# A change to a kernel

A Trainium2 kernel in raw Bass. Each change is traced through the code before it is run; then its result is given, and at the end why.

## The inputs

From the reference program:

~~~python
kernel_name = 'mk_early_fusion_d1_tok_img512_r4_4e34ba'
~~~

The reference program's inputs, by name, type and shape:

~~~text
x: float32 [8, 518, 518, 3]
txt: float32 [8, 77, 128]
L0_tok_conv_w: float32 [16, 16, 15, 128]
L0_tok_conv_b: float32 [128]
L0_tok_gamma: float32 [128]
L0_tok_beta: float32 [128]
L0_tok_dense_w: float32 [128, 128]
L0_tok_dense_b: float32 [128]
L0_attn_W_in: float32 [128, 1536]
L0_attn_b_in: float32 [1536]
L0_attn_W_out: float32 [512, 128]
L0_attn_b_out: float32 [128]
L0_ffn_pos_w: float32 [128, 1, 3]
L0_ffn_pos_b: float32 [128]
L0_ffn_qkv_w: float32 [384, 128]
L0_ffn_qkv_b: float32 [384]
L0_ffn_wo_w: float32 [128, 128]
L0_ffn_wo_b: float32 [128]
~~~

## The kernel

This version passes the check below. Parts that the changes do not touch are left out, as marked.

~~~python
from contextlib import ExitStack
import concourse.bass as bass
from concourse import mybir
B, IMG, CH = 8, 518, 3
P, D = 16, 128
G = (IMG - P) // P + 1
TXT = 77
L = G * G + TXT
NT = (L + 127) // 128
NPT = G * G // 128
LP = NT * 128
LAST = L - (NT - 1) * 128
U = P + 2
UV = U * CH
KU = 2 * UV
NK = U // 2
HA, DK = 8, 64
NP = HA // 2
HF, DF = 8, 16
TOK_EPS, EPS = 1e-3, 1e-5
NEG = -3.0e38
# ... lines 22 to 35 left out
def fill(name, c):
    n = FILLS.index(name)
    return n % 2, c * PER_CYCLE[n % 2] + n // 2
STEPS = 2 * NT
TILES = {2 + (NT - 1) * hh + max(i - 1, 0): [] for hh in range(2) for i in range(NT)}
for _hh in range(2):
    for _i in range(NT):
        TILES[2 + (NT - 1) * _hh + max(_i - 1, 0)].append(NT * _hh + _i)
NB = len(TILES)
HALF = 512
MAIN = 2 * HALF
TAIL = L - MAIN
def blocks(step):
# ... lines 49 to 103 stand in the diff
    ALU = mybir.AluOpType
    ACT = mybir.ActivationFunctionType
    AX = mybir.AxisListType
    ctx = ExitStack()
    with ctx:
        def sb(name, shape, dt=f32):
            return ctx.enter_context(nc.sbuf_tensor(name, shape, dt))
        def sem(name):
            return ctx.enter_context(nc.semaphore(name))
# ... lines 113 to 129 left out
        Wp = sb("Wp", [D, 3, 2, DK])
        O = sb("O", [128, NT, HA, DK])
        stack = sb("stack", [128, 2, HF, LP], bf16)
        qk = sb("qk", [128, 3, LP])
# ... lines 134 to 137 left out
        xT = sb("xT", [128, LP])
        xpT = sb("xpT", [128, LP])
# ... lines 140 to 146 stand in the diff
        st = sb("st", [128, NT, 6])
        mv = sb("mv", [128, NT, 2])
# ... lines 149 to 155 left out
        top = sb("top", [128, 3, 16])
        negtop = sb("negtop", [128, 3])
# ... lines 158 to 170 left out
        logit_ps = ctx.enter_context(nc.psum_tensor("logit_ps", [128, 3 * HALF], f32))
        causal_ps = ctx.enter_context(nc.psum_tensor("causal_ps", [128, 4 * HALF], f32))
        out_ps = ctx.enter_context(nc.psum_tensor("out_ps", [128, HALF], f32))
        ring = [logit_ps, causal_ps]
        score_ps = causal_ps[:, 0:MAIN]
        turn_ps = [causal_ps[:, MAIN + HALF * i:MAIN + HALF * i + HALF] for i in (0, 1)]
        causal_sums = out_ps[:, 0:2 * DK]
        sparse_sums = out_ps[:, 2 * DK:2 * DK + NT * (DF + 1)].rearrange("p (t e) -> p t e", t=NT)
# ... lines 179 to 201 left out
        score_done = sem("score_done")
        score_free = sem("score_free")
        rowmax = sem("rowmax")
        turn_done = sem("turn_done")
        turn_free = sem("turn_free")
        sum_done = sem("sum_done")
        sum_free = sem("sum_free")
# ... lines 209 to 214 left out
        logit_free = sem("logit_free")
        top8 = sem("top8")
# ... lines 217 to 223 stand in the diff
        frecip = sem("frecip")
        out2_done = sem("out2_done")
        out2_free = sem("out2_free")
        stored = sem("stored")
        held_v = sem("held_v")
        held_g = sem("held_g")
# ... lines 230 to 232 left out
            buf, n = fill(name, c)
            eng.wait_ge(ring_free[buf], n + 2)
# ... lines 235 to 243 stand in the diff
        conv_v = conv_w.rearrange("h w c d -> w c h d")
        FIRST_LOADS, ALL_LOADS = 17, 19
# ... lines 246 to 248 left out
        def _(sp):
# ... lines 250 to 265 left out
            for s, (du, dv) in enumerate(SHIFTS):
                for par in range(2):
                    ph0 = (par - du) % 2
                    t0 = (ph0 + du) // 2
                    for c in range(CH):
                        first = par * UV + dv * CH + c
# ... lines 272 to 300 left out
            def cycle(c, first, last):
# ... lines 302 to 315 left out
                for a, which in enumerate((Q_PARTS, K_PARTS)):
                    for r, s in enumerate(which):
                        sp.dma_start(stack[DF * r:DF * r + DF, a, :, :],
                                     scratch[a, s].rearrange("(h d) t -> d h t", h=HF)).then_inc(stacked, 16)
# ... lines 320 to 325 left out
            sp.wait_ge(stored, B * 32 + 16)
        @block.gpsimd
        def _(pool):
            nc.gpsimd.memset(stage[:, 0:5 * NK * D], 0.0).then_inc(zeroed, 1)
            nc.gpsimd.memset(ident[:, :], 0.0).then_inc(held_g, 1)
            nc.gpsimd.memset(mask_b[:, :], 0.0).then_inc(held_g, 1)
            nc.gpsimd.memset(X[0:32, 0, 0:UV], 0.0).then_inc(held_g, 1)
            nc.gpsimd.memset(H[:, NT - 1, :], 0.0).then_inc(h_free, 1)
            nc.gpsimd.memset(xpT[:, L:LP], 0.0).then_inc(held_g, 1)
            nc.gpsimd.memset(Vf[:, :, :, DF:DF + 1], 1.0).then_inc(held_g, 1)
            pool.wait_ge(held_g, 5)
            nc.gpsimd.affine_select(out=ident[:, :], in_=ident[:, :], compare_op=ALU.not_equal, fill=1.0,
                                    base=0, pattern=[[-1, 128]], channel_multiplier=1).then_inc(consts, 1)
            nc.gpsimd.affine_select(out=mask_b[:, :], in_=mask_b[:, :], compare_op=ALU.is_ge, fill=MASK,
                                    base=0, pattern=[[-1, 128]], channel_multiplier=1).then_inc(consts, 1)
            pool.wait_ge(consts, 2)
            nc.gpsimd.tensor_copy(ident_b[:, :], ident[:, :]).then_inc(consts, 1)
            pool.wait_ge(fold_loaded, 16 * 30)
            nc.gpsimd.tensor_tensor(Wf[0:KU], fold[0:KU, 0], fold[0:KU, 1], ALU.add).then_inc(setup_g, 1)
# ... lines 345 to 354 stand in the diff
                    for r in range(4):
# ... lines 356 to 372 stand in the diff
            return ring[buf], ring_done[buf]
        def chunks(start, width):
# ... lines 375 to 377 left out
        def _(pe):
            def transposes(dst, src_of, n, rows=128):
                for t in range(n):
                    last = nc.tensor.transpose(dst[0:rows, 128 * t:128 * t + 128], src_of(t), ident[:, :])
# ... lines 382 to 385 left out
            for q in range(NP):
# ... lines 387 to 401 left out
            def tokens(c):
                for name in tok_order():
                    kind, i = name
                    acc, done = fill_wait(pe, name, c)
# ... lines 406 to 408 left out
                    elif kind == "Y":
# ... lines 410 to 413 left out
                        last.then_inc(done, 1)
                    elif kind == "ZT":
                        pe.wait_ge(z_ready, c + 1)
                        transposes(acc, lambda t: X1[:, t, :], NPT).then_inc(done, 1)
                    else:
# ... lines 419 to 422 left out
                        last.then_inc(done, 1)
                acc, done = fill_wait(pe, "X1T", c)
                pe.wait_ge(x1_ready, c + 1)
                transposes(acc, lambda t: X1[:, t, :], NT).then_inc(done, 1)
                wait_copied(pe, "X1T", c)
                pe.sem_inc(held_pe, 1)
            def turn(base, n, srcs, ptlen=None):
                pe.wait_ge(turn_free, base + (n + 1))
                bank = turn_ps[n % 2]
                for j, src in enumerate(srcs):
                    w = src.shape[-1]
                    last = nc.tensor.transpose(bank[0:w, 128 * j:128 * j + 128], src, ident[:, :])
# ... lines 435 to 464 stand in the diff
                        for c0, c1 in chunks(0, L):
                            last = nc.tensor.matmul(logit_ps[:, c0:c1], stack[:, 0, h, 128 * i:128 * i + 128],
                                                    stack[:, 1, h, c0:c1], start=True, stop=True)
                        last.then_inc(logit_done, 1)
                    elif event in ("proj_q", "proj_k"):
                        s = int(event == "proj_k")
                        if s == 0:
                            pe.wait_ge(wp_loaded, c * (NP * 48) + (p * 48 + 48))
                        pe.wait_ge(score_free, score_number(c, p, s) + 1)
                        w = Wp[:, s, :, :].rearrange("c h d -> c (h d)")
                        for c0, c1 in chunks(0, MAIN):
                            last = nc.tensor.matmul(score_ps[:, c0:c1], w, xT[:, c0:c1], start=True, stop=True)
                        last.then_inc(score_done, 1)
                    elif event == "proj_v":
                        pe.wait_ge(score_free, score_number(c, p, 2) + 1)
                        w = Wp[:, 2, :, :].rearrange("c h d -> c (h d)")
                        for t in range(NPT):
                            last = nc.tensor.matmul(score_ps[:, 128 * t:128 * t + 128],
# ... lines 483 to 489 stand in the diff
                            last = nc.tensor.matmul(turn_ps[g % 2][:, 128 * s:128 * s + 128], w, xT[:, MAIN:LP],
                                                    start=True, stop=True)
                        last.then_inc(turn_done, 1)
                        pe.wait_ge(turn_free, base + (g + 2))
                        w = Wp[:, 2, :, :].rearrange("c h d -> c (h d)")
                        nc.tensor.matmul(turn_ps[(g + 1) % 2][:, 0:128], xT[:, MAIN:LP], w, start=True, stop=True
                                         ).then_inc(turn_done, 1)
# ... lines 497 to 510 stand in the diff
                                nc.tensor.matmul(bank[:, 0:TAIL], ident_b[:, :], mask_b[:, 0:TAIL],
                                                 start=False, stop=True).then_inc(turn_done, 1)
                            width = min(128 * (i + 1), MAIN)
                            for c0, c1 in chunks(HALF * j, width):
                                diagonal = i < NT - 1 and c1 == HALF * j + width
                                last = nc.tensor.matmul(score_ps[:, c0:c1], q,
                                                        qk[rows, 1, c0 - HALF * j:c1 - HALF * j],
# ... lines 518 to 520 left out
                            if i < NT - 1:
                                d0 = HALF * j + 128 * i
# ... lines 523 to 558 stand in the diff
                pe.wait_ge(out2_free, (c - 1) * 2 + 2)
                for t in range(NT):
# ... lines 561 to 563 left out
            def projections(c, first):
                pe.wait_ge(sum_free, c * (NP * NB) + (NP * NB + 1))
                if not first:
                    pe.wait_ge(out2_free, (c - 1) * 2 + 3)
                for f in range(NT // 3):
                    acc, done = fill_wait(pe, ("OT", f), c)
                    transposes(acc, lambda t: Oflat[:, 128 * (12 * f + t):128 * (12 * f + t) + 128], 12
                               ).then_inc(done, 1)
                acc, done = fill_wait(pe, "RES", c)
# ... lines 573 to 579 left out
                last.then_inc(done, 1)
                acc, done = fill_wait(pe, "X2T", c)
                pe.wait_ge(x2_ready, c + 1)
                transposes(acc, lambda t: X1[:, t, :], NT).then_inc(done, 1)
                pe.wait_ge(pos_v, c * 3 + 3)
                for s, name in enumerate(("FQ", "FK")):
                    acc, done = fill_wait(pe, name, c)
                    for c0, c1 in chunks(0, LP):
                        last = nc.tensor.matmul(acc[:, c0:c1], WT[:, s, :], xpT[:, c0:c1], start=True, stop=True)
                    last.then_inc(done, 1)
                acc, done = fill_wait(pe, "FV", c)
# ... lines 591 to 593 left out
                last.then_inc(done, 1)
            def sparse_inputs(c):
# ... lines 596 to 618 stand in the diff
            def taken(name, c):
                buf, n = fill(name, c)
                act.wait_ge(ring_done[buf], n + 1)
                return ring[buf], ring_free[buf]
            def seed(c, k, n):
# ... lines 624 to 626 left out
                nc.scalar.activation(rstd[:, 0:n], rstd[:, 0:n], ACT.Exp, scale=-0.5).then_inc(seeded, 1)
            def tokens(c):
                for i in range(NPT):
                    acc, free = taken(("XT", i), c)
                    nc.scalar.copy(XT[0:KU, i % 2, 0:128 * NK], acc[0:KU, 0:128 * NK]).then_inc(free, 1)
                seed(c, 0, NPT)
                acc, free = taken(("ZT", 0), c)
                nc.scalar.copy(xT[:, 0:128 * NPT], acc[:, 0:128 * NPT]).then_inc(free, 1)
# ... lines 635 to 692 stand in the diff
                            nc.scalar.activation(PB[:, MAIN:L], tail[:, :], ACT.Exp, bias=negmax[:, s, 0:1],
                                                 scale=1.0, accum_out=rowsum[:, s, 1:2])
                        for j, t in enumerate(TILES[n]):
                            o, width = HALF * j, min(128 * (t % NT + 1), MAIN)
                            last = nc.scalar.activation(PB[:, o:o + width], score_ps[:, o:o + width], ACT.Exp,
# ... lines 698 to 726 stand in the diff
            def projections(c):
                for f in range(NT // 3):
                    acc, free = taken(("OT", f), c)
                    nc.scalar.copy(OTs[:, 1536 * f:1536 * f + 1536], acc[:, 0:1536]).then_inc(free, 1)
                seed(c, 2, NT)
                acc, free = taken("X2T", c)
                nc.scalar.copy(xT[:, :], acc[:, 0:LP]).then_inc(free, 1)
                for s, name in enumerate(("FQ", "FK")):
                    acc, free = taken(name, c)
                    scale = D ** -0.5 if s == 0 else 1.0
                    nc.scalar.activation(qkf[:, s, :], acc[:, 0:LP], ACT.Identity, bias=fqkv[:, s:s + 1],
                                         scale=scale)
                    nc.scalar.activation(parts[:, s, 0, :], acc[:, 0:LP], ACT.Identity, bias=fqkv[:, s:s + 1],
                                         scale=scale).then_inc(free, 1)
                acc, free = taken("FV", c)
# ... lines 742 to 762 stand in the diff
            def taken(name, c):
                buf, n = fill(name, c)
# ... lines 765 to 770 left out
            for q in range(NP):
# ... lines 772 to 774 left out
            nc.vector.tensor_scalar(gW[:, :], dW[:, :], cols[:, 0:1], None, ALU.mult).then_inc(setup_v, 1)
            nc.vector.tensor_scalar(bqkv[:, :, 0], bqkv[:, :, 0], DK ** -0.5, None, ALU.mult).then_inc(setup_v, 1)
            nc.vector.tensor_scalar(fqkv[:, 0:1], fqkv[:, 0:1], D ** -0.5, None, ALU.mult).then_inc(setup_v, 1)
# ... lines 778 to 787 left out
            def layernorm(src, dst, n, eps, c, k, ready):
                base = 7 * k
# ... lines 790 to 802 left out
                nc.vector.tensor_tensor(w, w, y, ALU.mult).then_inc(ln_v, 1)
                dve.wait_ge(ln_v, c * 21 + (base + 5))
                nc.vector.tensor_scalar(w, w, -0.5, 1.5, ALU.mult, ALU.add).then_inc(ln_v, 1)
                dve.wait_ge(ln_v, c * 21 + (base + 6))
                nc.vector.tensor_tensor(y, y, w, ALU.mult).then_inc(ln_v, 1)
                dve.wait_ge(ln_v, c * 21 + (base + 7))
# ... lines 809 to 812 left out
            def tokens(c):
# ... lines 814 to 825 left out
                dve.wait_ge(x1_ready, c + 1)
                nc.vector.tensor_tensor(H[:, :, :], H[:, :, :], X1[:, :, :], ALU.add).then_inc(res_v, 1)
# ... lines 828 to 837 stand in the diff
                def wait_step():
# ... lines 839 to 848 stand in the diff
                                                       ALU.min)
                    else:
                        for j, t in enumerate(TILES[n]):
                            o, width = HALF * j, 128 * (t % NT + 1)
                            last = nc.vector.reduce_max(negmax[:, s, j:j + 1], score_ps[:, o:o + width], AX.X,
# ... lines 854 to 875 stand in the diff
                        hold(dve, logit_done, T + 1, held_v)
# ... lines 877 to 903 stand in the diff
                dve.wait_ge(frecip, (c - 1) * HF + (h + 1))
                nc.vector.tensor_tensor(Oc[:, :, :].rearrange("p t (h d) -> p t h d", h=HF)[:, :, h, :],
                                        sparse_sums[:, :, 0:DF], rden[:, :].unsqueeze(2).broadcast_to((128, NT, DF)),
                                        ALU.mult).then_inc(head_free, 1)
            def output(c):
                normalise(c, HF - 1)
# ... lines 910 to 912 left out
                nc.vector.tensor_tensor(OUTB[:, :, :].rearrange("p t d -> p (t d)"), ring[1][:, 0:LP],
                                        H1[:, :, :].rearrange("p t d -> p (t d)"), ALU.add).then_inc(out2_free, 1)
            def projections(c):
                acc, free = taken("RES", c)
                dve.wait_ge(res_v, c * 2 + 2)
                nc.vector.tensor_tensor(H1[:, :, :].rearrange("p t d -> p (t d)"), acc[:, 0:LP],
# ... lines 919 to 924 left out
                nc.vector.tensor_scalar(xpT[:, 0:L], xT[:, 0:L], posw1[:, :], cols[:, 5:6], ALU.mult, ALU.add
                                        ).then_inc(pos_v, 1)
                dve.wait_ge(pos_v, c * 3 + 1)
                nc.vector.scalar_tensor_tensor(xpT[:, 1:L], xT[:, 0:L - 1], cols[:, 2:3], xpT[:, 1:L],
                                               ALU.mult, ALU.add).then_inc(pos_v, 1)
                dve.wait_ge(pos_v, c * 3 + 2)
                nc.vector.scalar_tensor_tensor(xpT[:, 0:L - 1], xT[:, 1:L], cols[:, 4:5], xpT[:, 0:L - 1],
                                               ALU.mult, ALU.add).then_inc(pos_v, 1)
                for a, name in enumerate(("FQ", "FK")):
                    wait_copied(dve, name, c)
                    nc.vector.tensor_tensor(qkf[:, a, :], qkf[:, a, :], parts[:, a, 0, :], ALU.subtract
# ... lines 936 to 938 left out
                    dve.wait_ge(split_v, c * 6 + (3 * a + 2))
# ... lines 940 to 958 stand in the diff
        "L0_ffn_pos_b", "L0_ffn_qkv_w", "L0_ffn_qkv_b", "L0_ffn_wo_w", "L0_ffn_wo_b"]
def kernel(**inputs):
# ... lines 961 to 965 left out
    for name in _INS:
        a = np.ascontiguousarray(inputs[name])
        arrays[f"in_{name}"] = a
        args.append(nc.dram_tensor(f"in_{name}", a.shape, mybir.dt.from_np(a.dtype), kind="ExternalInput").ap())
    args.append(nc.dram_tensor("out_0", (B, L, D), mybir.dt.float32, kind="ExternalOutput").ap())
# ... lines 971 to 973 left out
~~~

## The check

Each version is built for the chip and then run in the instruction-level simulator with its race detector on. The run must end, and the outputs must be finite and agree with the reference within bounds. A version can fail by a data race, a semaphore race, a deadlock, NaN or inf, wrong values, a read of memory that it has not written, or a refusal by the build. The simulator fills memory that was never written with NaN and refuses most reads of bytes that still belong to an earlier tile. The race detector takes semaphore waits and drains, with what follows from them, as order. Queue order serves between TensorE's matmuls and transposes, except in the row-tile case below; on another engine it does not order a compute instruction's write after an earlier compute instruction's read, whatever the distance. It also counts as data races, when nothing orders them, two engines on one PSUM bank and 32-partition quadrant, reads included; two matmuls from different row tiles of one tiling mode into one bank and quadrant; and two Pool instructions in which different Q7 cores both read or both write the same 16 partitions, the cores being counted from each operand's start partition. A wait on an engine's compute instruction covers its earlier compute instructions. Most reads of SBUF or PSUM bytes last written under another tensor's name are refused, padding included.

## Change 1, to the kernel above

~~~diff
--- before.py
+++ after.py
@@ -49,55 +49,57 @@
     return [(t, k, HALF * j + 128 * k) for j, t in enumerate(TILES[step]) for k in range(t % NT + 1)]
 def fours(items):
     return [items[g:g + 4] for g in range(0, len(items), 4)]
-def round_events(sparse, causal, first):
-    ev = []
-    for n in range(STEPS):
-        if sparse:
-            ev.append(("logits", n))
-        if causal and n == 0:
-            ev.append(("proj_q", 0))
-        if causal and n == 1:
-            ev.append(("proj_v", 0))
-        if causal and n - 1 in TILES:
-            ev.append(("turn_causal", n - 1))
-        if causal and n in TILES:
-            ev.append(("scores", n))
-        if causal and n - 1 in TILES:
-            ev.append(("sum_causal", n - 1))
-        if sparse and (n >= 2 or not first):
-            ev.append(("weigh", n - 2))
-        if causal and n == 0:
-            ev.append(("proj_k", 0))
-        if causal and n == 1:
-            ev.append(("proj_last", 0))
-    if causal:
-        ev += [("turn_causal", STEPS - 1), ("sum_causal", STEPS - 1)]
-    return ev
-def count_groups(event, arg):
-    if event == "turn_causal":
-        return len(fours(blocks(arg)))
+WG = fours(range(NT))
+def step_events(n, sparse, causal, carried_sparse, carried_causal):
+    w = [("turn_sparse", n - 2, j) for j in range(len(WG))]
+    sw = [("sum_sparse", n - 2, j) for j in range(len(WG))]
+    if not (sparse if n >= 2 else carried_sparse):
+        w = sw = [None] * len(WG)
+    c, sc = [], []
+    if (causal and n - 1 in TILES) or (carried_causal and n == 0):
+        count = len(fours(blocks((n - 1) % STEPS)))
+        c = [("turn_causal", n - 1, j) for j in range(count)]
+        sc = [("sum_causal", n - 1, j) for j in range(count)]
+    c += [None] * (3 - len(c))
+    sc += [None] * (3 - len(sc))
+    ev = [("logits", n, 0) if sparse else None, w[0], w[1], sw[0], c[0],
+          ("proj_q", 0, 0) if causal and n == 0 else None,
+          ("proj_v", 0, 0) if causal and n == 1 else None,
+          ("scores", n, 0) if causal and n in TILES else None,
+          ("exp_all", n, 0) if sparse else None,
+          c[1], sw[1], sc[0], w[2], c[2], sw[2], sc[1], sc[2],
+          ("proj_k", 0, 0) if causal and n == 0 else None,
+          ("proj_last", 0, 0) if causal and n == 1 else None,
+          ("exp_causal", n, 0) if causal and n in TILES else None]
+    return [e for e in ev if e]
+def count_groups(event, n):
     if event == "scores":
-        return int(TILES[arg][0] % NT == NT - 1)
-    return {"weigh": len(fours(range(NT))), "proj_last": 2}.get(event, 0)
-def number_groups(sparse, causal, first):
-    at, n = {}, 0
-    for event, arg in round_events(sparse, causal, first):
-        at[event, arg] = n
-        n += count_groups(event, arg)
-    return at, n
-WEIGH = count_groups("weigh", 0)
-CAUSAL_GROUPS = number_groups(False, True, False)[1]
-SPARSE_GROUPS = number_groups(True, False, False)[1]
-assert CAUSAL_GROUPS % 2 == 0 and SPARSE_GROUPS % 2 == 0 and WEIGH * 2 % 2 == 0
-def groups_before(c, p, first):
-    per_round = CAUSAL_GROUPS + SPARSE_GROUPS
-    if isinstance(c, int) and c == 0:
-        return p * CAUSAL_GROUPS
-    own = SPARSE_GROUPS if isinstance(c, int) and c == B else per_round
-    done = NP * CAUSAL_GROUPS + (c - 1) * (NP * per_round)
-    return done if first else done + (p * own - 2 * WEIGH)
-def key_groups(n):
-    return [(g, min(g + 4, n)) for g in range(0, n, 4)]
+        return int(TILES[n][0] % NT == NT - 1)
+    return {"turn_causal": 1, "turn_sparse": 1, "proj_last": 2}.get(event, 0)
+def number_groups(start, steps, *kind):
+    at = {}
+    for n in range(steps):
+        for event in step_events(n, *kind):
+            at[event] = start
+            start += count_groups(*event[:2])
+    return at, start
+def round_groups(sparse, causal):
+    return (number_groups(0, STEPS, sparse, causal, False, False)[1],
+            number_groups(0, STEPS, sparse, causal, sparse, causal)[1])
+def groups_before(c, p):
+    own = round_groups(c != 0 if isinstance(c, int) else True, c != B if isinstance(c, int) else True)[1]
+    full, alone = round_groups(True, True)[1], round_groups(False, True)[1]
+    assert full % 2 == 0 and alone % 2 == 0 and own % 2 == 0
+    before = 0 if isinstance(c, int) and c == 0 else (c - 1) * (NP * full) + NP * alone
+    return before if isinstance(p, int) and p == 0 else before + (p - 1) * own
+def plan(c, p, sparse, causal, carried):
+    first = round_groups(sparse, causal)[0]
+    kind = (sparse, causal, sparse and carried, causal and carried)
+    steps = STEPS
+    if isinstance(p, int) and p == NP:
+        kind, steps = (False, False, sparse, causal), 2
+    at, _end = number_groups(first if carried else 0, steps, *kind)
+    return steps, kind, at, groups_before(c, p)
 def build(nc, x, txt, conv_w, conv_b, gamma, beta, dense_w, dense_b, W_in, b_in, W_out, b_out,
           pos_w, pos_b, qkv_w, qkv_b, wo_w, wo_b, out):
     f32, bf16 = mybir.dt.float32, mybir.dt.bfloat16
@@ -140,7 +142,6 @@
         Vf = sb("Vf", [128, NT, HF, DF + 1])
         A = sb("A", [128, 3, L])
         E1 = sb("E1", [128, 2, LP])
-        E2 = sb("E2", [128, L])
         PB = sb("PB", [128, LP])
         tail = sb("tail", [128, TAIL])
         PT = sb("PT", [128, 2, NT * 128])
@@ -217,7 +218,7 @@
         cut8 = sem("cut8")
         top16 = sem("top16")
         cut16 = sem("cut16")
-        rest = sem("rest")
+        marked = sem("marked")
         chosen = sem("chosen")
         weighed = sem("weighed")
         head_free = sem("head_free")
@@ -235,9 +236,13 @@
         def score_number(c, p, n):
             return c * (NP * (3 + NB)) + (p * (3 + NB) + n)
         def causal_step(c, p, step):
-            return c * (NP * NB) + (p * NB + (step - 2))
+            return c * (NP * NB) + (p * NB + (step - 2 if step >= 0 else step))
+        def step_scores(c, p, step):
+            return c * (NP * (3 + NB)) + (p * (3 + NB) + (step + 1 if step >= 0 else step))
         def sparse_tile(c, p, n):
             return (c - 1) * (HF * NT) + (p * STEPS + n)
+        def sums_read(m):
+            return m - 2 if m - 2 in TILES or m < 2 else -1
         def hold(eng, s, value, counter):
             eng.wait_ge(s, value)
             eng.sem_inc(counter, 1)
@@ -345,10 +350,10 @@
             for s in range(2, 5):
                 pool.wait_ge(setup_g, s - 1)
                 nc.gpsimd.tensor_tensor(Wf[0:KU], Wf[0:KU], fold[0:KU, s], ALU.add).then_inc(setup_g, 1)
-            pool.sem_inc(chosen, 1)
+            pool.sem_inc(chosen, 2)
             def halos(c):
                 if not (isinstance(c, int) and c == 0):
-                    hold(pool, chosen, (c - 1) * (HF * NT) + 1, held_g)
+                    hold(pool, chosen, (c - 1) * (HF * NT) + 2, held_g)
                 for i in range(NPT):
                     each = 96 if i == 0 else 64
                     hold(pool, x_loaded[i], c * each + each, held_g)
@@ -356,17 +361,21 @@
                         halo = X[32 * r:32 * r + 1, i, :].rearrange("p (u e) -> p u e", u=U)[:, 0:U, 0:CH]
                         last = nc.gpsimd.memset(halo, 0.0)
                     last.then_inc(x_ready, 1)
-            def differences(c):
+            def weights(c):
                 with pool.Fori(0, HF * NT // 6) as g:
                     for k in range(6):
-                        pool.wait_ge(rest, (c - 1) * (HF * NT) + (g * 6 + (k + 1)))
-                        nc.gpsimd.tensor_tensor(A[:, k % 3, :], E1[:, k % 2, 0:L], E2[:, :], ALU.subtract
+                        hold(pool, cut16, (c - 1) * (HF * NT) + (g * 6 + (k + 1)), held_g)
+                        nc.gpsimd.tensor_scalar(A[:, k % 3, :], A[:, k % 3, :], NEG, None, ALU.is_equal
+                                                ).then_inc(marked, 1)
+                        pool.wait_ge(logit_free, (c - 1) * (HF * NT) + (g * 6 + (k + 2)))
+                        hold(pool, marked, (c - 1) * (HF * NT) + (g * 6 + (k + 1)), held_g)
+                        nc.gpsimd.tensor_tensor(A[:, k % 3, :], A[:, k % 3, :], E1[:, k % 2, 0:L], ALU.mult
                                                 ).then_inc(chosen, 1)
             halos(0)
             with pool.Fori(1, B) as c:
                 halos(c)
-                differences(c)
-            differences(B)
+                weights(c)
+            weights(B)
         def fill_wait(pe, name, c):
             buf, n = fill(name, c)
             pe.wait_ge(ring_free[buf], n + 1)
@@ -435,30 +444,13 @@
                 last.then_inc(turn_done, 1)
             def copied(base, n):
                 pe.wait_ge(turn_free, base + (n + 3))
-            def weigh(c, p, n, base, g0):
-                i, h = n % NT, 2 * p + n // NT
-                pe.wait_ge(chosen, sparse_tile(c, p, n) + 2)
-                def group(j):
-                    turn(base, g0 + j, [A[:, n % 3, 128 * k:min(128 * k + 128, L)] for k in fours(range(NT))[j]])
-                def sums(j):
-                    copied(base, g0 + j)
-                    for k in fours(range(NT))[j]:
-                        rows = LAST if k == NT - 1 else 128
-                        last = nc.tensor.matmul(sparse_sums[:, i, :], PT[0:rows, 0, 128 * k:128 * k + 128],
-                                                Vf[0:rows, k, h, :], start=(k == 0), stop=(k == NT - 1))
-                    return last
-                group(0)
-                group(1)
-                if i == 0:
-                    pe.wait_ge(head_free, (c - 1) * HF + (2 * p + (n // NT + 1)))
-                sums(0)
-                group(2)
-                sums(1)
-                sums(2).then_inc(weighed, 1)
-            def a_round(c, p, sparse, causal, first):
-                at, _n = number_groups(sparse, causal, first)
-                base = groups_before(c, p, first)
-                for event, n in round_events(sparse, causal, first):
+            def a_round(c, p, sparse, causal, carried):
+                steps, kind, at, base = plan(c, p, sparse, causal, carried)
+                for m in range(steps):
+                    for key in step_events(m, *kind):
+                        tensor_event(c, p, m, key, sparse, causal, at, base)
+            def tensor_event(c, p, m, key, sparse, causal, at, base):
+                    event, n, j = key
                     if event == "logits":
                         pe.wait_ge(logit_free, sparse_tile(c, p, n) + 1)
                         h, i = 2 * p + n // NT, n % NT
@@ -483,7 +475,7 @@
                                                     xT[:, 128 * t:128 * t + 128], w, start=True, stop=True)
                         last.then_inc(score_done, 1)
                     elif event == "proj_last":
-                        g = at[event, n]
+                        g = at[key]
                         pe.wait_ge(turn_free, base + (g + 1))
                         for s in range(2):
                             w = Wp[:, s, :, :].rearrange("c h d -> c (h d)")
@@ -497,14 +489,14 @@
                     elif event == "scores":
                         order = n - 2
                         if order == 0:
-                            copied(base, at["proj_last", 0] + 1)
+                            copied(base, at["proj_last", 0, 0] + 1)
                         pe.wait_ge(score_free, score_number(c, p, 3 + order) + 1)
                         for j, t in enumerate(TILES[n]):
                             hh, i = divmod(t, NT)
                             rows = slice(DK * hh, DK * hh + DK)
                             q = qk[rows, 0, 128 * i:128 * i + 128]
                             if i == NT - 1:
-                                g = at[event, n]
+                                g = at[key]
                                 pe.wait_ge(turn_free, base + (g + 1))
                                 bank = turn_ps[g % 2]
                                 nc.tensor.matmul(bank[:, 0:TAIL], q, qk[rows, 1, MAIN:L], start=True, stop=False)
@@ -523,36 +515,43 @@
                                 last = nc.tensor.matmul(score_ps[:, d0:d0 + 128], ident_b[:, :], mask_b[:, :],
                                                         start=False, stop=True)
                         last.then_inc(score_done, 1)
+                    elif event == "turn_sparse":
+                        if j == 0:
+                            pe.wait_ge(chosen, sparse_tile(c, p, n) + 3)
+                        turn(base, at[key], [A[:, n % 3, 128 * k:min(128 * k + 128, L)] for k in WG[j]])
+                    elif event == "sum_sparse":
+                        i, h = n % NT, 2 * p + n // NT
+                        if j == 0 and causal:
+                            pe.wait_ge(sum_free, causal_step(c, p, sums_read(m)) + 2)
+                        if j == 0 and i == 0:
+                            pe.wait_ge(head_free, (c - 1) * HF + (2 * p + (n // NT + 1)))
+                        copied(base, at["turn_sparse", n, j])
+                        for k in WG[j]:
+                            rows = LAST if k == NT - 1 else 128
+                            last = nc.tensor.matmul(sparse_sums[:, i, :], PT[0:rows, 0, 128 * k:128 * k + 128],
+                                                    Vf[0:rows, k, h, :], start=(k == 0), stop=(k == NT - 1))
+                        if j == len(WG) - 1:
+                            last.then_inc(weighed, 1)
                     elif event == "turn_causal":
-                        pe.wait_ge(score_free, score_number(c, p, 3 + n - 2) + 2)
-                        for j, four in enumerate(fours(blocks(n))):
-                            turn(base, at[event, n] + j,
-                                 [PB[:, o:o + (LAST if k == NT - 1 else 128)] for _t, k, o in four])
+                        if j == 0:
+                            pe.wait_ge(score_free, score_number(c, p, 3 + n - 2) + 2)
+                        turn(base, at[key], [PB[:, o:o + (LAST if k == NT - 1 else 128)]
+                                             for _t, k, o in fours(blocks(n % STEPS))[j]])
                     elif event == "sum_causal":
-                        pe.wait_ge(sum_free, causal_step(c, p, n) + 1)
-                        if sparse and n == NT + 1:
-                            pe.wait_ge(head_free, (c - 1) * HF + (2 * p + 2))
-                        copied(base, at["turn_causal", n] + len(fours(blocks(n))) - 1)
-                        for q, (t, k, _o) in enumerate(blocks(n)):
+                        if j == 0:
+                            pe.wait_ge(sum_free, causal_step(c, p, n) + 1)
+                        copied(base, at["turn_causal", n, j])
+                        groups = fours(blocks(n % STEPS))
+                        for q, (t, k, _o) in enumerate(groups[j]):
                             hh, i = divmod(t, NT)
-                            j = TILES[n].index(t)
+                            o = DK * TILES[n % STEPS].index(t)
                             rows = LAST if k == NT - 1 else 128
-                            last = nc.tensor.matmul(causal_sums[:, DK * j:DK * j + DK],
-                                                    PT[0:rows, 1, 128 * q:128 * q + 128],
+                            last = nc.tensor.matmul(causal_sums[:, o:o + DK],
+                                                    PT[0:rows, 1, 512 * j + 128 * q:512 * j + 128 * q + 128],
                                                     Vp[0:rows, k, DK * hh:DK * hh + DK],
                                                     start=(k == 0), stop=(k == i))
-                        last.then_inc(sum_done, 1)
-                    else:
-                        if causal:
-                            before = n + 1 if n >= 1 else 1
-                            pe.wait_ge(sum_free, causal_step(c, p, before) + 2)
-                        weigh(c, p, n, base, at[event, n])
-            def sparse_tail(c, causal):
-                base = groups_before(c, NP, False)
-                if causal:
-                    pe.wait_ge(sum_free, c * (NP * NB) + (NP * NB + 1))
-                for j, n in enumerate((-2, -1)):
-                    weigh(c, NP, n, base, WEIGH * j)
+                        if j == len(groups) - 1:
+                            last.then_inc(sum_done, 1)
             def output(c):
                 pe.wait_ge(head_free, (c - 1) * HF + (HF + 1))
                 transposes(ring[0], lambda t: Oc[:, t, :], NT).then_inc(out2_done, 1)
@@ -596,23 +595,25 @@
                 pe.wait_ge(stacked, (c - 1) * 256 + 256)
                 wait_copied(pe, "FV", c - 1)
             tokens(0)
-            with pe.Fori(0, NP) as p:
-                a_round(0, p, False, True, False)
+            a_round(0, 0, False, True, False)
+            with pe.Fori(1, NP) as p:
+                a_round(0, p, False, True, True)
+            a_round(0, NP, False, True, True)
             projections(0, True)
             with pe.Fori(1, B) as c:
                 tokens(c)
                 sparse_inputs(c)
-                a_round(c, 0, True, True, True)
+                a_round(c, 0, True, True, False)
                 with pe.Fori(1, NP) as p:
-                    a_round(c, p, True, True, False)
-                sparse_tail(c, True)
+                    a_round(c, p, True, True, True)
+                a_round(c, NP, True, True, True)
                 output(c)
                 projections(c, False)
             sparse_inputs(B)
-            a_round(B, 0, True, False, True)
+            a_round(B, 0, True, False, False)
             with pe.Fori(1, NP) as p:
-                a_round(B, p, True, False, False)
-            sparse_tail(B, False)
+                a_round(B, p, True, False, True)
+            a_round(B, NP, True, False, True)
             output(B)
         @block.scalar
         def _(act):
@@ -635,58 +636,55 @@
                 seed(c, 1, NT)
                 acc, free = taken("X1T", c)
                 nc.scalar.copy(xT[:, :], acc[:, 0:LP]).then_inc(free, 1)
-            def copy_turned(slot, q0, n, last_rows=False):
-                full = n - last_rows
-                bank = copy_turned.bank
+            def copy_turned(bank, slot, q0, tiles):
+                short = tiles[-1] == NT - 1
+                full = len(tiles) - short
                 if full:
                     last = nc.scalar.copy(PT[:, slot, 128 * q0:128 * (q0 + full)], bank[:, 0:128 * full])
-                if last_rows:
+                if short:
                     o = 128 * (q0 + full)
                     last = nc.scalar.copy(PT[0:LAST, slot, o:o + 128], bank[0:LAST, 128 * full:128 * full + 128])
                 last.then_inc(turn_free, 1)
-            def a_round(c, p, sparse, causal, first):
-                at, _n = number_groups(sparse, causal, first)
-                base = groups_before(c, p, first)
+            def a_round(c, p, sparse, causal, carried):
+                steps, kind, at, base = plan(c, p, sparse, causal, carried)
                 def turned(g):
                     act.wait_ge(turn_done, base + (g + 1))
-                    copy_turned.bank = turn_ps[g % 2]
                     return turn_ps[g % 2]
                 def projected(s):
                     hold(act, score_done, score_number(c, p, s) + 1, held_a)
-                for n in range(STEPS):
-                    if causal and n == 0:
+                for key in [e for m in range(steps) for e in step_events(m, *kind)]:
+                    event, n, j = key
+                    if event == "turn_sparse":
+                        copy_turned(turned(at[key]), 0, 4 * j, WG[j])
+                    elif event == "turn_causal":
+                        copy_turned(turned(at[key]), 1, 4 * j, [k for _t, k, _o in fours(blocks(n % STEPS))[j]])
+                    elif event == "proj_q":
                         projected(0)
                         nc.scalar.activation(qk[:, 0, 0:MAIN], score_ps, ACT.Identity, bias=bqkv[:, p, 0:1],
                                              scale=DK ** -0.5).then_inc(score_free, 1)
-                    if causal and n == 1:
+                    elif event == "proj_v":
                         projected(2)
                         nc.scalar.copy(qk[:, 2, 0:MAIN], score_ps).then_inc(score_free, 1)
-                    if causal and ("scores", n) in at and count_groups("scores", n):
-                        bank = turned(at["scores", n])
-                        nc.scalar.copy(tail[:, :], bank[:, 0:TAIL]).then_inc(turn_free, 1)
-                    if sparse and (n >= 1 or not first):
-                        exp_rest(c, p, n - 1)
-                    if sparse and (n >= 2 or not first):
-                        for j, four in enumerate(fours(range(NT))):
-                            turned(at["weigh", n - 2] + j)
-                            copy_turned(0, four[0], len(four), four[-1] == NT - 1)
-                    if sparse:
-                        exp_all(c, p, n)
-                    if causal and n == 0:
+                    elif event == "proj_k":
                         projected(1)
                         nc.scalar.activation(qk[:, 1, 0:MAIN], score_ps, ACT.Identity, bias=bqkv[:, p, 1:2],
                                              scale=1.0).then_inc(score_free, 1)
-                    if causal and n == 1:
-                        g = at["proj_last", 0]
-                        bank = turned(g)
+                    elif event == "proj_last":
+                        bank = turned(at[key])
                         act.sem_inc(held_a, 1)
                         nc.scalar.activation(qk[:, 0, MAIN:LP], bank[:, 0:128], ACT.Identity,
                                              bias=bqkv[:, p, 0:1], scale=DK ** -0.5)
                         nc.scalar.activation(qk[:, 1, MAIN:LP], bank[:, 128:256], ACT.Identity,
                                              bias=bqkv[:, p, 1:2], scale=1.0).then_inc(turn_free, 1)
-                        bank = turned(g + 1)
-                        nc.scalar.copy(qk[:, 2, MAIN:LP], bank[:, 0:128]).then_inc(turn_free, 1)
-                    if causal and n in TILES:
+                        nc.scalar.copy(qk[:, 2, MAIN:LP], turned(at[key] + 1)[:, 0:128]).then_inc(turn_free, 1)
+                    elif event == "scores" and count_groups(event, n):
+                        nc.scalar.copy(tail[:, :], turned(at[key])[:, 0:TAIL]).then_inc(turn_free, 1)
+                    elif event == "exp_all":
+                        act.wait_ge(chosen, sparse_tile(c, p, n) + 1)
+                        act.wait_ge(cut8, sparse_tile(c, p, n) + 1)
+                        nc.scalar.activation(E1[:, n % 2, 0:L], logit_ps[:, 0:L], ACT.Exp,
+                                             bias=negtop[:, n % 3:n % 3 + 1], scale=1.0).then_inc(logit_free, 1)
+                    elif event == "exp_causal":
                         act.wait_ge(rowmax, causal_step(c, p, n) + 1)
                         s = n % 2
                         if TILES[n][0] % NT == NT - 1:
@@ -698,29 +696,6 @@
                                                         bias=negmax[:, s, j:j + 1], scale=1.0,
                                                         accum_out=rowsum[:, s, j:j + 1])
                         last.then_inc(score_free, 1)
-                        q0 = 0
-                        for j, four in enumerate(fours(blocks(n))):
-                            turned(at["turn_causal", n] + j)
-                            copy_turned(1, q0, len(four), four[-1][1] == NT - 1)
-                            q0 += 4
-            def exp_all(c, p, n):
-                act.wait_ge(cut8, sparse_tile(c, p, n) + 1)
-                nc.scalar.activation(E1[:, n % 2, 0:L], logit_ps[:, 0:L], ACT.Exp,
-                                     bias=negtop[:, n % 3:n % 3 + 1], scale=1.0).then_inc(logit_free, 1)
-            def exp_rest(c, p, n):
-                act.wait_ge(cut16, sparse_tile(c, p, n) + 1)
-                act.wait_ge(chosen, sparse_tile(c, p, n) + 1)
-                nc.scalar.activation(E2[:, :], A[:, n % 3, :], ACT.Exp, bias=negtop[:, n % 3:n % 3 + 1],
-                                     scale=1.0).then_inc(rest, 1)
-            def sparse_tail(c):
-                exp_rest(c, NP, -1)
-                base = groups_before(c, NP, False)
-                for m in range(2):
-                    for j, four in enumerate(fours(range(NT))):
-                        g = WEIGH * m + j
-                        act.wait_ge(turn_done, base + (g + 1))
-                        copy_turned.bank = turn_ps[g % 2]
-                        copy_turned(0, four[0], len(four), four[-1] == NT - 1)
             def output(c):
                 act.wait_ge(out2_done, (c - 1) * 2 + 1)
                 nc.scalar.copy(OcT[:, :], ring[0][:, 0:LP]).then_inc(out2_free, 1)
@@ -742,21 +717,23 @@
                 nc.scalar.copy(Vf[:, :, :, 0:DF], acc[:, 0:LP].rearrange("p (t h d) -> p t h d", t=NT, h=HF)
                                ).then_inc(free, 1)
             tokens(0)
-            with act.Fori(0, NP) as p:
-                a_round(0, p, False, True, False)
+            a_round(0, 0, False, True, False)
+            with act.Fori(1, NP) as p:
+                a_round(0, p, False, True, True)
+            a_round(0, NP, False, True, True)
             projections(0)
             with act.Fori(1, B) as c:
                 tokens(c)
-                a_round(c, 0, True, True, True)
+                a_round(c, 0, True, True, False)
                 with act.Fori(1, NP) as p:
-                    a_round(c, p, True, True, False)
-                sparse_tail(c)
+                    a_round(c, p, True, True, True)
+                a_round(c, NP, True, True, True)
                 output(c)
                 projections(c)
-            a_round(B, 0, True, False, True)
+            a_round(B, 0, True, False, False)
             with act.Fori(1, NP) as p:
-                a_round(B, p, True, False, False)
-            sparse_tail(B)
+                a_round(B, p, True, False, True)
+            a_round(B, NP, True, False, True)
             output(B)
         @block.vector
         def _(dve):
@@ -828,10 +805,11 @@
                 dve.wait_ge(res_v, c * 2 + 1)
                 nc.vector.tensor_tensor(H[:, :, :], H[:, :, :], bcast(boutB[:, :], NT), ALU.add).then_inc(res_v, 1)
             SMALL = 2 * 2 + NB + 2
-            def a_round(c, p, sparse, causal, first):
-                at, _n = number_groups(sparse, causal, first)
-                base = groups_before(c, p, first)
-                small = [0]
+            CARRIED = 3
+            def a_round(c, p, sparse, causal, carried):
+                steps, kind, at, base = plan(c, p, sparse, causal, carried)
+                sparse, causal = kind[0], kind[1]
+                small = [-CARRIED if kind[3] else 0]
                 def step(ins):
                     ins.then_inc(causal_v, 1)
                     small[0] += 1
@@ -839,10 +817,10 @@
                     dve.wait_ge(causal_v, c * (NP * SMALL) + (p * SMALL + small[0]))
                 def row_max(n):
                     s = n % 2
-                    dve.wait_ge(score_done, score_number(c, p, 3 + n - 2) + 1)
+                    dve.wait_ge(score_done, step_scores(c, p, n) + 1)
                     if TILES[n][0] % NT == NT - 1:
                         step(nc.vector.reduce_max(negparts[:, 0:1], score_ps, AX.X, negate=True))
-                        dve.wait_ge(turn_free, base + (at["scores", n] + 3))
+                        dve.wait_ge(turn_free, base + (at["scores", n, 0] + 3))
                         step(nc.vector.reduce_max(negparts[:, 1:2], tail[:, :], AX.X, negate=True))
                         wait_step()
                         last = nc.vector.tensor_tensor(negmax[:, s, 0:1], negparts[:, 0:1], negparts[:, 1:2],
@@ -854,22 +832,24 @@
                                                         negate=True)
                     last.then_inc(rowmax, 1)
                 def causal_out(n):
-                    s, k = n % 2, len(TILES[n])
-                    dve.wait_ge(score_free, score_number(c, p, 3 + n - 2) + 2)
-                    if TILES[n][0] % NT == NT - 1:
+                    s, tiles = n % 2, TILES[n % STEPS]
+                    k = len(tiles)
+                    dve.wait_ge(sum_done, causal_step(c, p, n) + 1)
+                    dve.wait_ge(score_free, step_scores(c, p, n) + 2)
+                    if tiles[0] % NT == NT - 1:
                         step(nc.vector.tensor_tensor(rowsum[:, s, 0:1], rowsum[:, s, 0:1], rowsum[:, s, 1:2],
                                                      ALU.add))
                         wait_step()
                     step(nc.vector.reciprocal(rinv[:, 0:k], rowsum[:, s, 0:k]))
                     wait_step()
-                    dve.wait_ge(sum_done, causal_step(c, p, n) + 1)
+                    pair = p if n >= 0 else p - 1
                     o_v = O[:, :, :, :].rearrange("p t (q e) d -> p t q e d", e=2)
-                    for j, t in enumerate(TILES[n]):
+                    for j, t in enumerate(tiles):
                         hh, i = divmod(t, NT)
-                        last = nc.vector.tensor_scalar(o_v[:, i, p, hh, :], causal_sums[:, DK * j:DK * j + DK],
+                        last = nc.vector.tensor_scalar(o_v[:, i, pair, hh, :], causal_sums[:, DK * j:DK * j + DK],
                                                        rinv[:, j:j + 1], None, ALU.mult)
                     last.then_inc(sum_free, 1)
-                for n in range(STEPS):
+                for n in range(steps):
                     s = n % 3
                     T = sparse_tile(c, p, n) if sparse else None
                     if sparse:
@@ -877,27 +857,24 @@
                         nc.vector.max(top[:, s, 0:8], logit_ps[:, 0:L]).then_inc(top8, 1)
                         dve.wait_ge(top8, T + 1)
                         nc.vector.tensor_scalar(negtop[:, s:s + 1], top[:, s, 0:1], -1.0, None, ALU.mult)
-                    if causal and n - 1 in TILES:
-                        causal_out(n - 1)
+                    if kind[3] if n < 2 else causal and n - 2 in TILES:
+                        causal_out(n - 2)
+                    if n == 2 and kind[2]:
+                        normalise(c, 2 * p - 1)
+                    if n == NT + 2 and sparse:
+                        normalise(c, 2 * p)
                     if sparse:
-                        if n >= 3 or not first:
+                        if n >= 3 or kind[2]:
                             hold(dve, weighed, T - 2, held_v)
                         nc.vector.match_replace(A[:, s, :], top[:, s, 0:8], logit_ps[:, 0:L], NEG
                                                 ).then_inc(cut8, 1)
+                        hold(dve, cut8, T + 1, held_v)
+                        nc.vector.max(top[:, s, 8:16], A[:, s, :]).then_inc(top16, 1)
                     if causal and n in TILES:
                         row_max(n)
                     if sparse:
-                        hold(dve, cut8, T + 1, held_v)
-                        nc.vector.max(top[:, s, 8:16], A[:, s, :]).then_inc(top16, 1)
-                        if n == 1 and not first:
-                            normalise(c, 2 * p - 1)
-                        if n == NT + 1:
-                            normalise(c, 2 * p)
                         hold(dve, top16, T + 1, held_v)
                         nc.vector.match_replace(A[:, s, :], top[:, s, 8:16], A[:, s, :], NEG).then_inc(cut16, 1)
-                if causal:
-                    causal_out(STEPS - 1)
-                    assert small[0] == SMALL
             def normalise(c, h):
                 dve.wait_ge(weighed, (c - 1) * (HF * NT) + (h * NT + NT))
                 nc.vector.reciprocal(rden[:, :], sparse_sums[:, :, DF]).then_inc(frecip, 1)
@@ -940,19 +917,23 @@
                     nc.vector.tensor_tensor(parts[:, a, 2, :], qkf[:, a, :], parts[:, a, 1, :], ALU.subtract
                                             ).then_inc(split_v, 1)
             tokens(0)
-            with dve.Fori(0, NP) as p:
-                a_round(0, p, False, True, False)
+            a_round(0, 0, False, True, False)
+            with dve.Fori(1, NP) as p:
+                a_round(0, p, False, True, True)
+            a_round(0, NP, False, True, True)
             projections(0)
             with dve.Fori(1, B) as c:
                 tokens(c)
-                a_round(c, 0, True, True, True)
+                a_round(c, 0, True, True, False)
                 with dve.Fori(1, NP) as p:
-                    a_round(c, p, True, True, False)
+                    a_round(c, p, True, True, True)
+                a_round(c, NP, True, True, True)
                 output(c)
                 projections(c)
-            a_round(B, 0, True, False, True)
+            a_round(B, 0, True, False, False)
             with dve.Fori(1, NP) as p:
-                a_round(B, p, True, False, False)
+                a_round(B, p, True, False, True)
+            a_round(B, NP, True, False, True)
             output(B)
 _INS = ["x", "txt", "L0_tok_conv_w", "L0_tok_conv_b", "L0_tok_gamma", "L0_tok_beta", "L0_tok_dense_w",
         "L0_tok_dense_b", "L0_attn_W_in", "L0_attn_b_in", "L0_attn_W_out", "L0_attn_b_out", "L0_ffn_pos_w",
~~~

### Trace

1. Hunks in order.
- `step_events`, `number_groups`, `round_groups`, `groups_before`, `plan` replace the round lists. Causal step 17 and sparse steps 16 and 17 now carry into the next round. This touches turn group numbers and `turn_ps` parity.
- `E2` is removed and `rest` becomes `marked`.
- `causal_step` gains negative steps; `step_scores` and `sums_read` are new.
- Pool: `chosen` is seeded with 2, `halos` waits for +2, and `weights` marks A in place, then multiplies by E1.
- PE: `weigh` is split into `turn_sparse` and `sum_sparse`, and causal turns and sums go by group. PT, `out_ps`, `score_free`, `sum_free` and `turn_free` are touched.
- ACT: one event loop, with `exp_all` waiting on `chosen`.
- DVE: `causal_out` lags by two steps, `normalise` moves, and `small` starts at -3 when carried.
- Drivers: rounds run 0, 1..NP-1, NP on each engine.

2. Constants. G = 32, L = 1101, NT = 9, LAST = 77, STEPS = 18, NP = 4. TILES has keys 2..17, so NB = 16: `TILES[2] = [0, 1]`, `TILES[9] = [8]`, `TILES[17] = [17]`. Causal groups for steps 2..9 are 1,1,1,2,2,2,2,3 = 14, and the same again for 10..17.

3. Do the turn numbers join across rounds? Causal only, uncarried: `proj_last` 2, tail scores 2, turns 28 - 3 = 25, total 29. Carried: 32. Round 1 has base 0 and starts at 29; round 2 has base 32 and starts at 32 + 29 = 61 = 29 + 32. The p = NP round starts at 96 + 29 = 125 and adds 3, giving 128 = 4·32. With sparse, first = 77 and own = 86: 77 + 3·86 + 9 = 344 = 4·86. Bases are even, so the bank parity holds. `base + (n + 1)` frees group n-2 and `copied` adds two more for group n. This closes.

4. Is the Pool arithmetic sound? `match_replace` writes NEG at the 16 chosen places. `is_equal` against NEG gives 1 there and 0 elsewhere, and the product with E1 equals the old difference. E1 is at most 1, so no inf times 0 arises. All operands are SBUF fp32. The wait `logit_free >= T + 2` means the exp of tile T is done, given that `logits` itself waits for T + 1. `marked` orders the two Pool instructions.

5. Does E1 with two slots hold? `exp_all` T waits `chosen >= T + 1`. With the seed of 2, that is tiles up to T-2 multiplied, which is the last reader of E1[T%2]. The PE wait `sparse_tile + 3` is tile T chosen. The same chain (`logit_done` T, exp T-1, `chosen` T, `cut16` T-3) orders the rewrite of `top[:, s]` after its last read on DVE. This closes.

6. Is PT overwritten early? The copy of group 0 of the next step waits its `turn_done`, and that transpose follows the previous step's sums on PE. The Trainium skill (TensorE page) says matmuls complete in program order, so slots 0 and 1 are safe.

7. DVE counts. SMALL = 22 = 4 (row max) + 16 reciprocals + 2 adds. The carried outputs use 1 (step 16) and 2 (step 17), which is CARRIED = 3. Round 0 makes 19 increments and round 1 starts at 22 - 3 = 19. `rinv` is rewritten only after `sum_done(n)`, which PE gives after `sum_free` of n-1; the earlier placement of that wait covers the reuse. This closes.

8. Trace c = 0, p = 0. At step 2 PE writes scores; ACT exponentiates after `rowmax`. At step 3 PE runs `turn_causal(2)`, waiting `score_number(0,0,3) + 2` = 5. Three projection frees plus exp(2) plus the initial 1 make 5, so it is met. `sum_causal(2)` waits `sum_free >= 1`. DVE takes it at its step 4, and PE's step 4 sum waits `sum_free >= 2`, which DVE gives after `sum_done(2)`. No cycle arises. The round ends with `scores(17)` and `exp_causal(17)`.

9. What are the `score_free` totals? Per round: `proj_q`, `proj_v`, `proj_k` one each, and `exp_causal` sixteen, so 19 = 3 + NB. The seed line is left out. The printed pairs "write after m + 1" (`score_free, score_number(c, p, s) + 1`) and "m has been read at m + 2" (`score_free, score_number(c, p, 3 + n - 2) + 2`) agree only with a seed of 1. After round 0, once exp(17) is done, `score_free` is 1 + 19 = 20.

10. Carried step in c = 0, p = 1. `step_events(0, False, True, False, True)` gives `("turn_causal", -1, 0)`, then `proj_q`, then the other turns and sums. PE meets `turn_causal` with n = -1, j = 0 and runs `pe.wait_ge(score_free, score_number(c, p, 3 + n - 2) + 2)`. Here 3 - 1 - 2 = 0, so the value is 19 + 0 + 2 = 21. Step 17 of the previous round has number 18, which would call for 20.

11. Is the number off because indices 3 + (step - 2) shift for negative steps? Yes. The round's first three numbers are projections, so step -1 must map to -1, as `step_scores` does with `step + 1 if step >= 0 else step`. DVE uses `step_scores`; this PE line does not. The value asked for is that of this round's `proj_q` after ACT has read it.

12. Can anything raise `score_free` from 20 to 21? The next increment is ACT's copy in `proj_q`, which holds on `score_done >= 20`. That needs PE's `proj_q` matmuls of this round, which come after the blocked wait in PE's stream. ACT's first event in the round is also `turned(at["turn_causal", -1, 0])`, waiting `turn_done` of a transpose that PE has not issued. DVE in step 0 can run `causal_out(-2)`; at step 1 it waits `sum_done` for step 17, which PE never reaches. No engine shown outside this cycle adds to `score_free`; ACT increments it in projections and exps alone. PE, ACT and DVE stop.

13. Would another fault come first? Round 0 of cycle 0 is uncarried and traced clean in step 8. Vp's definition is left out, but no new projection of p = 1 has run by the block. `sums_read` and the sparse waits are used only from c = 1 on. The build sees ordinary loop arithmetic; keys such as `at["proj_last", 0, 0]` and `at["scores", n, 0]` exist.

14. Weighing. The Pool rewrite, group numbering, PT reuse and DVE counters close. The carried causal turn waits one `score_free` too many, for an increment that only a later instruction of the same PE stream can cause. This is certain on every schedule and is met at c = 0, p = 1, step 0. The forecast is a hang.

Verdict before the run: it deadlocks (chance of passing: 3 in 100).

### Result

The version deadlocked.

~~~text
DeadlockException: Deadlock detected!
simulate(): machine quiescent with 6 timeline(s) still parked — deadlock:
  Core 0: PE waits for ACT, ACT waits for PE.
  The program has branches, so an instruction said to be still to come may never run.
  Core 0: PE is stuck at I-12544 (FusedRegOps, just before kernel.py:443): score_free (Sem132) is 20 and must be >= 21. ACT I-7278 (Activation, kernel.py:663) would add 1, but comes 4 instructions after I-7265, where ACT is stuck; 56 more instructions would add to it.
  Core 0: ACT is stuck at I-7265 (TensorCopy, kernel.py:643): turn_done (Sem134) is 29 and must be >= 30. PE I-1444 (Matmult, kernel.py:443) would add 1, but comes 4 instructions after I-12544, where PE is stuck; 314 more instructions would add to it.
  Core 0: DVE is stuck at I-9611 (RegisterAlu, just before kernel.py:840): sum_done (Sem136) is 15 and must be >= 16. PE I-1484 (Matmult, kernel.py:549) would add 1, but comes 27 instructions after I-12544, where PE is stuck; 48 more instructions would add to it.
  Core 0: SP is stuck at I-12479 (FusedRegOps, just before kernel.py:312): wp_free (Sem130) is 2 and must be >= 3. PE I-1510 (Matmult, kernel.py:508) would add 1, but comes 44 instructions after I-12544, where PE is stuck; 2 more instructions would add to it.
  Core 0: PL is stuck at I-661 (EventSemaphore, just before kernel.py:362): x_loaded0 (Sem108) is 96 and must be >= 192. SP I-166 (DMACopy, kernel.py:297) would add 16, but comes 8 instructions after I-12479, where SP is stuck; 11 more instructions would add to it.
~~~

## Trying a fix

Step 11 found the deadlock: PE's carried `turn_causal` asks 21 of `score_free`, 19 + 0 + 2, where step 17's exp leaves 20. The repair is `step_scores(c, p, n) + 2`, which maps step -1 to -1 and equals the old number for later steps. The hang hides a second fault, which the message does not show. The new event order places `sc[0]` between `sw[1]` and `sw[2]`, yet `causal_sums` and `sparse_sums` share the bank `out_ps`. By the Trainium skill (PSUM page) the causal matmul with `start=True` clears the written bits of the whole bank in its quadrants, so the sparse matmul of k = 8 would overwrite the sum over k = 0..7. A repair can finish the open sparse group first; placing `sc[0]` after `sw[2]` does so and keeps the turns interleaved.

~~~diff
--- before.py
+++ after.py
@@ -68,5 +68,5 @@
           ("scores", n, 0) if causal and n in TILES else None,
           ("exp_all", n, 0) if sparse else None,
-          c[1], sw[1], sc[0], w[2], c[2], sw[2], sc[1], sc[2],
+          c[1], sw[1], w[2], c[2], sw[2], sc[0], sc[1], sc[2],
           ("proj_k", 0, 0) if causal and n == 0 else None,
           ("proj_last", 0, 0) if causal and n == 1 else None,
@@ -535,5 +535,5 @@
                     elif event == "turn_causal":
                         if j == 0:
-                            pe.wait_ge(score_free, score_number(c, p, 3 + n - 2) + 2)
+                            pe.wait_ge(score_free, step_scores(c, p, n) + 2)
                         turn(base, at[key], [PB[:, o:o + (LAST if k == NT - 1 else 128)]
                                              for _t, k, o in fours(blocks(n % STEPS))[j]])
~~~

The carried wait becomes 19 - 1 + 2 = 20, already reached, so PE issues the transposes that ACT waits for. Moving `sc[0]` changes no turn number, since sums count no groups, and no sparse sum waits for a causal sum of its own step. The closing round also uses the corrected number. What remains is an unseen race in the carried rounds or in left-out lines such as the definition of `Vp`; the counts recounted otherwise close. Chance of passing: 77 in 100.

The patched version passed the check.

The run confirms that 20 on `score_free` is enough for the carried turn and that the new order of sums passes; the patched version was not run on a chip. The patch cures the deadlock. No run tested either hunk alone, so the need for the second rests on the bank rule and not on a result. It gives up only running `sc[0]` before `w[2]`, `c[2]` and `sw[2]`; the finer turns and the causal carry stay.

## Why change 1 failed

The three projections hold numbers 0 to 2 of each round, so `3 + n - 2` is right only for n of 2 or more. The kernel before ran `("turn_causal", STEPS - 1)` inside its own round, so n was never negative there. The rule is the code's own semaphore arithmetic, confirmed by the message. A chip would hang too: the Trainium skill's page on debugging hangs names unsatisfiable semaphore waits as a cause.

The second rule concerns `out_ps`, and no run showed its breach: an accumulation group left open in a bank is broken by another group's `start=True` in the same quadrants, even at other columns. The chip raises no error for it and gives wrong numbers. Before the change, `weigh` issued `sums(0)`, `sums(1)` and `sums(2)` with only transposes into `turn_ps` between them, and each `sum_causal` was one whole event, so neither kind of sum cut into the other.

The trace in hindsight. The forecast of a hang was right. Step 10 decided it with 21 against 20, and steps 11 and 12 closed the cycle. One phrase in step 1 is off: sparse steps 16 and 17 do not "now" carry, since the kernel before already ran them in the next round as `("weigh", n - 2)` with n of 0 and 1; only the causal carry is new.

The trace also left a gap. It checked counts, slots and waits of the new order, but not which accumulation groups stay open in `out_ps` when `sc[0]` comes between `sw[1]` and `sw[2]`. The failing run could not show this, since it stopped in cycle 0, before any sparse sum.

Recounted: 29 turn groups in round 0 match `turn_done` 29; 15 causal sums match `sum_done` 15, so DVE passes `causal_out(-2)`, which needs 15, and stops at 16, as step 12 says. Steps 8 and 9 took a `score_free` seed of 1 whose line is left out; the printed 20 confirms it. The readings of step 3 rest likewise on a left-out `turn_free` seed. The sparse parts of steps 4 and 5 were not reached in the failing run; the patched version ran them and passed.

To carry over. When a software-pipelined step is carried into the next round as a negative step, evaluate every semaphore formula at that negative value, above all where the round's numbering begins with other events, and compare the writer's and all readers' helpers. When sums are split and interleaved, check also that no group starts with `start=True` in a PSUM bank and quadrant where another group still has matmuls to add.
